# A change to a kernel

A Trainium2 kernel in raw Bass. Each change is traced through the code before it is run; then its result is given, and at the end why.

## The inputs

From the reference program:

~~~python
kernel_name = 'mk_xattn_ffn_d1_seqx_r4_7d5f06'
~~~

The reference program's inputs, by name, type and shape:

~~~text
x: float32 [32, 256, 256]
ctx_1024: float32 [32, 256, 256]
mask_BxS2_bf0: bool [32, 256]
L0_xattn_Wq: float32 [256, 1024]
L0_xattn_Wk: float32 [256, 1024]
L0_xattn_Wv: float32 [256, 1024]
L0_xattn_Wo: float32 [1024, 256]
L0_xattn_bo: float32 [256]
L0_ffn_router_w: float32 [32, 256]
L0_ffn_router_b: float32 [32]
L0_ffn_weights1: float32 [32, 256, 64]
L0_ffn_bias1: float32 [32, 64]
L0_ffn_weights2: float32 [32, 64, 256]
L0_ffn_bias2: float32 [32, 256]
~~~

## The kernel

This version passes the check below. Parts that the changes do not touch are left out, as marked.

~~~python
import numpy as np
import concourse.bass as bass
import concourse.mybir as mybir
F32 = mybir.dt.float32
F32R = mybir.dt.float32r
BF16 = mybir.dt.bfloat16
I32 = mybir.dt.int32
U32 = mybir.dt.uint32
U8 = mybir.dt.uint8
ALU = mybir.AluOpType
ACT = mybir.ActivationFunctionType
AX = mybir.AxisListType
B, N, D, H, DH = 32, 256, 256, 16, 64
INNER = H * DH
E, FH_ = 32, 64
PAIRS = H // 2
STEPS = B * PAIRS
TOK = B * N
PAGE = 128
PAGES = (TOK - (E - 1) + PAGE - 1) // PAGE + (E - 1)
ROW = 260
C_MEAN, C_RSTD, C_ID, C_EXP = 256, 257, 258, 259
GRP = 5
NRT, NFX, NFO = 24, 4, 8
NFH = 3
NGRP = PAGES // GRP
ROUND = 1.5 * 2.0 ** 23 * PAGE
WARM = 18
PG = 15
FLT_MAX = float(np.finfo(np.float32).max)
EPS = 1e-5
ITEMS = [("v", 1, 0), ("xT", 0, 1), ("v", 2, 0), ("v", 3, 0), None, ("v", 0, 1), ("x2T", 0, -1), ("lg", 0, -1)]
AHEAD = 3
SLOTS = 4
NXR = 3
FIRST, LAST = -13, STEPS + 20
def items_of(i):
    row, k = i // PAIRS, i % PAIRS
    out = []
    if 0 <= i + AHEAD < STEPS:
        out.append(("qk", (i + AHEAD) // PAIRS, (i + AHEAD) % PAIRS))
    if ITEMS[k]:
        kind, idx, ahead = ITEMS[k]
        out.append((kind, row + ahead, idx))
    return [it for it in out if 0 <= it[1] < B]
def attention_ffn_kernel(nc, x, ctx, mask, wq, wk, wv, wo, bo, rwt, rb, w1, w2, b1, out):
    from contextlib import ExitStack
    x_v = x.rearrange("b (t p) d -> b p t d", p=128)
    c_v = ctx.rearrange("b (c p) n -> b p c n", p=128)
    out_v = out.rearrange("b n d -> (b n) d")
    order = [it for i in range(FIRST, LAST) for it in items_of(i)]
    seq = {it: n for n, it in enumerate(order)}
    with ExitStack() as c:
        def sb(name, shape, dt=F32):
            return c.enter_context(nc.sbuf_tensor(name, shape, dt))
        def sem(name):
            return c.enter_context(nc.semaphore(name))
        pages = nc.dram_tensor("pages", [PAGES * PAGE, ROW], F32, kind="Internal").ap()
        pages_g = pages.rearrange("(g p) c -> p g c", p=128)
        with nc.sbuf_tensor("wqkv", [128, 6, 2, INNER], F32R) as WW:
            W = {n: [WW[:, 2 * k + part, :, :] for part in range(2)] for k, n in enumerate("qkv")}
        EW = sb("ew", [128, E, 128 + D])
        WO = (sb("woh", [128, PAIRS, D], F32R), sb("wol", [128, PAIRS, D], F32R))
        RWT = sb("rwt", [128, 2, E])
        RB = sb("rb", [128, 2, E])
        BO = sb("bo", [128, 2, D])
        ident = sb("ident", [128, 128])
        tri = sb("tri", [128, 128], BF16)
        ones = sb("ones", [128, 128], BF16)
# ... lines 70 to 72 left out
        onesf = sb("onesf", [128, E])
        pre = sb("pre", [128, ROW])
        X = sb("x", [128, 2, 2, D])
        CT = sb("ct", [128, 2, 2, N])
        XBO = sb("xbo", [128, 2, 2, D])
        XH = sb("xh", [128, 2, D])
        XT = (sb("xth", [128, 2, 2, N], F32R), sb("xtl", [128, 2, 2, N], F32R))
        CTT = (sb("ctth", [128, 2, 2, N], F32R), sb("cttl", [128, 2, 2, N], F32R))
        QK = sb("qk", [128, SLOTS, 4, N], F32R)
        QK2 = sb("qk2", [128, SLOTS, 2, 2, N], F32R)
        KD = sb("kd", [128, SLOTS, 2, N], F32R)
        V = sb("v", [128, 2, 2, INNER])
        PBT = sb("pbt", [128, 2, 2, 2, 386])
        PB, PT = PBT[:, 0, :, :, :], PBT[:, 1, :, :, :]
        OT = (sb("oth", [128, 2, N], F32R), sb("otl", [128, 2, N], F32R))
        MK = sb("mk", [128, 2, N], U8)
        MF = sb("mf", [128, N])
        MN = sb("mn", [128, N])
        M = sb("m", [128, 2, 384])
        DG = sb("dg", [128, 2, 128])
# ... lines 93 to 98 left out
        XR = sb("xr", [128, NXR, 2, ROW])
        XX = sb("xx", [128, 2, 2, D])
        XH2, X2T = XX[:, 0, :, :], XX[:, 1, :, :]
        LG = sb("lg", [128, 2, E])
# ... lines 103 to 105 left out
        OH = sb("oh", [128, 2, E], BF16)
        RK = sb("rk", [128, 2, E])
# ... lines 108 to 115 left out
        pbt_flat = PBT[:, :, :, :, :].rearrange("p k a h n -> p (k a h n)")
        ct_flat = CT[:, :, :, :].rearrange("p a c n -> p (a c n)")
        x_flat = X[:, :, :, :].rearrange("p a t d -> p (a t d)")
        xbo_flat = XBO[:, :, :, :].rearrange("p a t d -> p (a t d)")
        xr_flat = XR[:, :, :, :].rearrange("p a t c -> p (a t c)")
        xx_flat = XX[:, :, :, :].rearrange("p a t d -> p (a t d)")
        def parts(a, n, count, at=0):
            return [a[:, at + j * n:at + (j + 1) * n] for j in range(count)]
        RT = parts(v_flat, ROW, 15) + parts(pbt_flat, ROW, NRT - 15)
        FX = parts(xx_flat, D, 4)
        FXT, FHT, FH = parts(x_flat, D, 2), parts(x_flat, 128, NFH, 2 * D), parts(ct_flat, FH_, NFH)
        B1 = xbo_flat[:, 0:E]
        FO = [MF[:, :], MN[:, :], DG[:, :, :].rearrange("p j n -> p (j n)")] + parts(M[:, :, :].rearrange("p j n -> p (j n)"), D, 3) + parts(XH[:, :, :].rearrange("p t d -> p (t d)"), D, 2)
        PIECES = [("q", 0, 128), ("k", 0, 128), ("q", 128, 512), ("k", 128, 512), ("v", 0, 512), ("q", 512, 1024), ("k", 512, 1024),
                  ("v", 512, 1024), ("o", 0, D)]
        STG = [v_flat[:, 0:256], v_flat[:, 256:512], v_flat[:, 512:1280], v_flat[:, 1280:2048], pbt_flat[:, 0:1024], xr_flat[:, 0:1024],
               xx_flat[:, :], pbt_flat[:, 1544:2568], v_flat[:, 2048:4096]]
        def piece(k, part):
            n, c0, c1 = PIECES[k]
            w = WO if n == "o" else W[n]
            return STG[k].rearrange("p (c n) -> p c n", c=PAIRS if n == "o" else 2), w[part][:, :, c0:c1]
        PS = c.enter_context(nc.psum_tensor("ps", [128, 8, 512], F32))
        B_S, B_PT, B_O, B_WO, B_IT = 0, 2, 4, 5, 6
        B_H, B_Y, B_U = 2, 4, 6
        SCORES = ((B_S + 1, 0, 1, 1), (B_S, 0, 0, 0), (B_S, 128, 1, 0), (B_S, N, 0, 1))
        RKP = PS[:, B_O, 320:320 + 3 * E]
        l_w = [sem(f"l_w{k}") for k in range(len(PIECES))]
        l_qk = [sem(f"l_qk{j}") for j in range(SLOTS)]
        l_c = [sem(f"l_c{j}") for j in range(5)]
        l_x, l_ct, l_mk = ([sem(f"{n}{j}") for j in range(2)] for n in ("l_x", "l_ct", "l_mk"))
        l_pre = [sem(f"l_pre{j}") for j in range(NGRP)]
        w_lo = [sem(f"w_lo{k}") for k in range(len(PIECES))]
        p_s, p_it, p_pt, p_pv, p_wo, p_rk = (sem(n) for n in ("p_s", "p_it", "p_pt", "p_pv", "p_wo", "p_rk"))
        a_w, a_ex, a_pt, a_oh, a_xt, a_ct, a_qk, a_v, a_x2t = (
            sem(n) for n in ("a_w", "a_ex", "a_pt", "a_oh", "a_xt", "a_ct", "a_qk", "a_v", "a_x2t"))
        (v_c, v_mx, v_rc, v_pn, v_ol, v_xt, v_st, v_xh, v_dg, v_x2, v_s2, v_xh2, v_lg, v_oh, v_cn, v_pg, v_ad, v_t, v_ql, v_fx, v_m8, v_mi, v_ex) = (
            sem(n) for n in ("v_c", "v_mx", "v_rc", "v_pn", "v_ol", "v_xt", "v_st", "v_xh", "v_dg", "v_x2", "v_s2", "v_xh2",
                             "v_lg", "v_oh", "v_cn", "v_pg", "v_ad", "v_t", "v_ql", "v_fx", "v_m8", "v_mi", "v_ex"))
        g_c, g_rs, g_xb, g_m, g_r2, g_id, g_t, g_kd, g_ct = (
            sem(n) for n in ("g_c", "g_rs", "g_xb", "g_m", "g_r2", "g_id", "g_t", "g_kd", "g_ct"))
        g_sc = [[sem(f"g_sc{j}{t}") for t in range(2)] for j in range(NXR)]
        f_rt = [sem(f"f_rt{j}") for j in range(NRT)]
        f_w = [sem(f"f_w{j}") for j in range(3)]
        f_o = [sem(f"f_o{j}") for j in range(NFO)]
        fv_x, fp_t, fa_t, fp_h, fa_h, fp_u, fa_u, fp_y, fv_o, fv_1 = (
            sem(n) for n in ("fv_x", "fp_t", "fa_t", "fp_h", "fa_h", "fp_u", "fa_u", "fp_y", "fv_o", "fv_1"))
        def waiter(eng):
            seen = {}
            def need(s, n):
                if n > seen.get(s.name, 0):
                    seen[s.name] = n
                    eng.wait_ge(s, n)
            return need
        def evacuated(n):
            if n < 0:
                return []
            kind, b, idx = order[n]
            return {"xT": [(a_xt, b + 1), (v_xt, b + 1)], "qk": [(a_qk, PAIRS * b + idx + 1), (v_ql, PAIRS * b + idx + 1)], "v": [(a_v, 4 * b + idx + 1)],
                    "x2T": [(a_x2t, b + 1)], "lg": [(v_lg, b + 1)]}[kind]
        def flat(a):
            return a.rearrange("p c n -> p (c n)")
        def bank_of(it):
            return B_IT + seq[it] % 2
        def jobs(i, k):
            b, r = divmod(i - k, PAIRS)
            return b if r == 0 and 0 <= b < B else None
        SPLITS = {-8: (0, 1), -7: (2,), -6: (3,), -4: (4,), -2: (5,), -1: (6,), 0: (7,), 1: (8,)}
        DVE_SPLITS = 5
        K_ST1, K_RS1, K_XH = -11, -9, -8
        K_LOAD, K_CT, K_M, K_DG, K_XB = -16, -7, -6, -4, -3
        K_X2, K_RS2, K_XH2, K_LG, K_RK, K_PG, K_ADDR = 11, 12, 13, 15, 18, 19, 22
        def split_low(eng, need, k):
            need(a_w, k + 1)
            src, hi = piece(k, 0)
            eng.tensor_tensor(piece(k, 1)[1], src, hi.bitcast(F32), ALU.subtract).then_inc(w_lo[k], 1)
        def expert_of(eng, need, j):
            need(f_rt[j % NRT], 16 * (j // NRT + 1))
            return eng.value_load(RT[j % NRT][0:1, C_EXP:C_EXP + 1].bitcast(I32), min_val=0, max_val=E - 1)
        block = c.enter_context(nc.Block())
        @block.sync
        def _(sp):
            need = waiter(sp)
            def load(b, first=None):
                j = b % 2
                if b >= 2:
                    need(v_xh, 2 * (b - 1))
                    need(g_xb, b - 1)
                sp.dma_start(X[:, j, :, :], x_v[b]).then_inc(l_x[j], 16)
                if b >= 2:
                    need(g_ct, b - 1)
                sp.dma_start(CT[:, j, :, :], c_v[b]).then_inc(l_ct[j], 16)
                if b >= 2:
                    need(g_m, 4 * (b - 1))
                if first:
                    for k in range(5):
                        first(k)
                sp.dma_start(MK[:, j, :], mask[b].partition_broadcast(128)).then_inc(l_mk[j], 16)
            def spread(i):
                j = i % SLOTS
                need(g_kd, 1)
                need(v_ql, i + 1)
                need(p_s, 2 * (i - SLOTS + 1))
                for h in range(2):
                    own, other = slice(64 * h, 64 * h + 64), slice(64 - 64 * h, 128 - 64 * h)
                    sp.dma_start(QK2[own, j, h, :, :].bitcast(F32), QK[own, j, 0:2, :].bitcast(F32)).then_inc(l_qk[j], 16)
                    sp.dma_start(QK2[other, j, h, :, :].bitcast(F32), QK[own, j, 0:4:3, :].bitcast(F32)).then_inc(l_qk[j], 16)
                    sp.dma_start(KD[own, j, :, 128 * h:128 * h + 128].bitcast(F32), QK[own, j, 1:4:2, 0:128].bitcast(F32)).then_inc(l_qk[j], 16)
            def weights(k):
                n, c0, c1 = PIECES[k]
                src = {"q": wq, "k": wk, "v": wv, "o": wo}[n].rearrange("(c p) n -> p c n", p=128)
                sp.dma_start(piece(k, 0)[0], src[:, :, c0:c1]).then_inc(l_w[k], 16)
            load(0, weights)
            sp.dma_start(BO[:, 0, :], bo.partition_broadcast(128)).then_inc(l_c[0], 16)
            sp.dma_start(BO[:, 1, :], bo.partition_broadcast(128)).then_inc(l_c[1], 16)
            for k in range(5, 8):
                weights(k)
            load(1)
            weights(8)
            sp.dma_start(RWT[:, :, :], rwt.rearrange("(c p) e -> p c e", p=128)).then_inc(l_c[2], 16)
            sp.dma_start(RB[:, 0, :], rb.partition_broadcast(128)).then_inc(l_c[3], 16)
            sp.dma_start(RB[:, 1, :], rb.partition_broadcast(128)).then_inc(l_c[4], 16)
            need(g_c, 2)
            for i in range(FIRST, LAST):
                if 0 <= i + AHEAD < STEPS:
                    spread(i + AHEAD)
                b = jobs(i, K_LOAD)
                if b is not None and b >= 2:
                    load(b)
                if 0 <= i < NGRP:
                    sp.dma_start(pages_g[:, GRP * i:GRP * i + GRP, :],
                                 pre[:, :].unsqueeze(1).to_broadcast([128, GRP, ROW])).then_inc(l_pre[i], 16)
            need(p_it, max(seq[("qk", B - 1, PAIRS - 1)], seq[("v", B - 1, 3)]) + 1)
            sp.dma_start(EW[:, :, 0:128], w1).then_inc(f_w[0], 16)
            sp.dma_start(EW[0:FH_ + 1, :, 128:128 + D], w2).then_inc(f_w[1], 16)
            need(v_x2, B)
            sp.dma_start(B1[0:FH_, :], b1).then_inc(f_w[2], 16)
            for j in range(NXR):
                for t in range(2):
                    need(g_sc[j][t], 16 * len(range(j, B, NXR)))
            need(p_pv, STEPS)
            for j in range(PAGES):
                if j >= NRT:
                    need(fv_o, j - NRT + 1)
                    need(f_o[(j - NRT) % NFO], 16 * ((j - NRT) // NFO + 1))
                sp.dma_start(RT[j % NRT], pages[j * PAGE:j * PAGE + PAGE, :]).then_inc(f_rt[j % NRT], 16)
            for j in range(NFO):
                need(f_o[j], 16 * len(range(j, PAGES, NFO)))
        @block.tensor
        def _(pe):
            need = waiter(pe)
            need(v_c, 1)
            for _ in range(WARM):
                pe.matmul(PS[:, B_S, :], ones[:, :], ones[:, :].unsqueeze(1).to_broadcast([128, 4, 128]), start=True, stop=True)
            need(g_c, 13)
            def product(dst, stat, mov, first, last):
                (sh, sl), (mh, ml) = stat, mov
                pe.matmul(dst, sh, mh, start=first, stop=False)
                pe.matmul(dst, sh, ml, start=False, stop=False)
                return pe.matmul(dst, sl, mh, start=False, stop=last)
            def item(it):
                kind, b, idx = it
                n = seq[it]
                j = b % 2
                bank = PS[:, bank_of(it), :]
                for s, v in evacuated(n - 2):
                    need(s, v)
                if kind == "xT":
                    need(v_xh, 2 * (b + 1))
                    for ch in range(2):
                        for t in range(2):
                            ins = pe.transpose(bank[:, ch * 256 + t * 128:ch * 256 + t * 128 + 128],
# ... lines 287 to 310 left out
                elif kind == "lg":
                    need(l_c[2], 16)
                    need(a_x2t, b + 1)
                    for t in range(2):
                        for ch in range(2):
                            ins = pe.matmul(bank[:, t * E:t * E + E], X2T[:, ch, t * 128:t * 128 + 128], RWT[:, ch, :],
                                            start=ch == 0, stop=ch == 1)
                ins.then_inc(p_it, 1)
            def scores(i):
                j = i % SLOTS
                need(l_qk[j], 96 * (i // SLOTS + 1))
                need(v_mx, 4 * i)
                def second(h, dst):
                    r = slice(64 * h, 64 * h + 64)
                    pe.matmul(dst, QK2[:, j, h, 0, 128:N], QK2[:, j, h, 1, :], start=True, stop=False)
                    return pe.matmul(dst, QK[r, j, 2, 128:N], QK[r, j, 1, :], start=False, stop=True)
                second(1, PS[:, B_S + 1, 0:N]).then_inc(p_s, 1)
                for n, (q, k) in enumerate(((0, 0), (0, 1), (2, 0))):
                    pe.matmul(PS[:, B_S, 0:N], QK[:, j, q, 0:128], KD[:, j, k, :], start=n == 0, stop=n == 2)
                second(0, PS[:, B_S, N:2 * N]).then_inc(p_s, 1)
            def transposes(i):
                for h in range(2):
                    need(v_pn, 4 * i + 3 + h)
                    need(a_pt, 2 * (i - 1) + h + 1)
                    for k in range(3):
                        ins = pe.transpose(PS[:, B_PT + h, k * 128 + k // 2:k * 128 + k // 2 + 128],
                                           PB[:, i % 2, h, k * 128:k * 128 + 128], ident[:, :])
                    ins.then_inc(p_pt, 1)
            def ranks_of(b):
                i = min(PAIRS * b + K_RK - 2, STEPS)
                need(v_oh, 2 * (b + 1))
                need(a_oh, i)
                need(v_ol, i)
                pe.matmul(RKP[:, 0:E], tri[:, :], OH[:, 0, :], start=True, stop=True)
                pe.matmul(RKP[:, E:2 * E], tri[:, :], OH[:, 1, :], start=True, stop=False)
                pe.matmul(RKP[:, E:2 * E], ones[:, :], OH[:, 0, :], start=False, stop=True)
                pe.matmul(RKP[:, 2 * E:3 * E], ones[:, :], OH[:, 0, :], start=True, stop=False)
                pe.matmul(RKP[:, 2 * E:3 * E], ones[:, :], OH[:, 1, :], start=False, stop=True).then_inc(p_rk, 1)
            def values(i):
                b, p = divmod(i, PAIRS)
# ... lines 351 to 357 left out
                for k in range(2):
                    for h in range(2):
                        col = (2 * p + h) * 64
                        ins = pe.matmul(PS[64 * h:64 * h + 64, B_O, 128 * k:N + 1], V[:, j, k, col:col + 64],
                                        PT[:, i % 2, h, 257 * k:257 + 129 * k], start=k == 0, stop=k == 1)
                ins.then_inc(p_pv, 1)
            def project(i):
                b, p = divmod(i, PAIRS)
# ... lines 366 to 370 left out
                for t in range(2):
# ... lines 372 to 375 left out
                    ins = pe.matmul(dst, ol, wh, start=False, stop=p == PAIRS - 1, skip_group_check=True)
                ins.then_inc(p_wo, 1)
            for i in range(FIRST, LAST):
                its = items_of(i)
# ... lines 380 to 396 left out
                if 0 <= i - 3 < STEPS:
                    project(i - 3)
            def f_transposes(j):
                need(fv_x, j + 1)
                if j < 2:
                    need(v_mx, 4 * STEPS)
                need(fa_t, j - 1)
                for ch in range(2):
                    ins = pe.transpose(PS[:, j % 2, ch * 128:ch * 128 + 128], FX[j % NFX][:, ch * 128:ch * 128 + 128], ident[:, :])
                ins.then_inc(fp_t, 1)
            experts = {}
            def weights(j, rows, cols):
                return EW[rows, bass.ds(experts[j], 1), cols].rearrange("p e n -> p (e n)")
            def f_hidden(j):
                need(fa_t, j + 1)
                need(fa_h, j - 1)
                for k in range(2):
                    need(f_w[k], 16)
                for ch in range(2):
                    ins = pe.matmul(PS[:, B_H + j % 2, 0:FH_], FXT[j % 2][:, ch * 128:ch * 128 + 128],
                                    weights(j, slice(0, 128), slice(ch * FH_, ch * FH_ + FH_)), start=ch == 0, stop=ch == 1)
                ins.then_inc(fp_h, 1)
            def f_turn(j):
                need(fa_h, j + 1)
                need(fa_u, j - 1)
                pe.transpose(PS[0:FH_, B_U + j % 2, 0:128], FH[j % NFH], ident[:, :]).then_inc(fp_u, 1)
            def f_out(j):
                need(fa_u, j + 1)
                need(fv_o, j - 1)
                ins = pe.matmul(PS[:, B_Y + j % 2, 0:D], FHT[j % NFH][0:FH_ + 1, :], weights(j, slice(0, FH_ + 1), slice(128, 128 + D)),
                                start=True, stop=True)
                ins.then_inc(fp_y, 1)
            def keep_warm(n):
                need(v_mx, 4 * STEPS)
                for _ in range(n):
                    pe.matmul(PS[:, B_S, :], XT[0][:, 0, 0, 0:128], XT[0][:, 0, :, :], start=True, stop=True)
            keep_warm(28)
            need(a_pt, 2 * STEPS)
            need(a_oh, STEPS)
            need(v_ol, STEPS)
            need(v_x2, B)
            need(fv_1, NFH)
            for j in range(PAGES + 3):
                if j < PAGES:
                    experts[j] = expert_of(pe, need, j)
                for k, job in enumerate((f_transposes, f_hidden, f_turn, f_out)):
                    if 0 <= j - k < PAGES:
                        job(j - k)
        @block.scalar
        def _(act):
            need = waiter(act)
            def split(k):
                need(l_w[k], 16)
                src, hi = piece(k, 0)
                act.copy(hi, src).then_inc(a_w, 1)
            def evacuate(it):
                kind, b, idx = it
                if kind == "lg":
                    return
                j = b % 2
                bank = PS[:, bank_of(it), :]
                need(p_it, seq[it] + 1)
                if kind == "xT":
                    act.copy(XT[0][:, j, :, :].rearrange("p c n -> p (c n)"), bank).then_inc(a_xt, 1)
                elif kind == "qk":
                    i = PAIRS * b + idx
                    need(p_s, 2 * (i - SLOTS + 1))
                    act.copy(QK[:, i % SLOTS, 0:2, :].rearrange("p s n -> p (s n)"), bank).then_inc(a_qk, 1)
                elif kind == "v":
                    for k in range(4) if b == 0 else (8,):
                        need(w_lo[k], 1)
                    t, half = idx % 2, idx // 2
                    act.copy(V[:, j, t, half * 512:half * 512 + 512], bank).then_inc(a_v, 1)
                else:
                    act.copy(X2T[:, :, :].rearrange("p c n -> p (c n)"), bank).then_inc(a_x2t, 1)
            def context_high(b):
                need(l_ct[b % 2], 16 * (b // 2 + 1))
                if b >= 2:
                    need(p_it, max(seq[("qk", b - 2, PAIRS - 1)], seq[("v", b - 2, 3)]) + 1)
                act.copy(flat(CTT[0][:, b % 2, :, :]), flat(CT[:, b % 2, :, :])).then_inc(a_ct, 1)
            for i in range(FIRST, LAST):
                its = items_of(i)
# ... lines 479 to 483 left out
                if 0 <= i - 3 < STEPS:
                    k = i - 3
                    need(v_fx, k + 1)
                    need(p_wo, k - 1)
                    act.copy(OT[0][:, k % 2, :], PS[:, B_O, 0:N]).then_inc(a_oh, 1)
                if 0 <= i < STEPS:
                    for n, (_bank, _at, h, qb) in enumerate(SCORES):
                        q = 2 * h + qb
                        need(v_mx, 4 * i + n + 1)
                        need(v_rc, 3 * (i - 1))
                        buf = PB[:, i % 2, h, qb * 128:128 + 256 * qb]
                        act.activation(buf, buf, ACT.Exp, bias=nm[:, i % 2, q:q + 1], scale=-1.0,
                                       accum_out=sm[:, i % 2, q:q + 1]).then_inc(a_ex, 1)
                if 0 <= i - 1 < STEPS:
                    k = i - 1
                    for h in range(2):
                        need(p_pt, 2 * k + h + 1)
                        need(p_pv, k - 1)
                        need(w_lo[7], 1)
                        act.copy(PT[:, k % 2, h, 0:385], PS[:, B_PT + h, 0:385]).then_inc(a_pt, 1)
                for it in its:
                    evacuate(it)
            def f_h(j):
                need(fp_h, j + 1)
                need(fp_u, j - NFH + 1)
                act.copy(FH[j % NFH], PS[:, B_H + j % 2, 0:FH_]).then_inc(fa_h, 1)
            def f_turned(j):
                need(fp_u, j + 1)
                need(fp_y, j - NFH + 1)
                need(f_w[2], 16)
                act.activation(FHT[j % NFH][0:FH_, :], PS[0:FH_, B_U + j % 2, 0:128], ACT.Relu, scale=1.0,
                               bias=B1[0:FH_, bass.ds(experts[j], 1)]).then_inc(fa_u, 1)
            def f_xt(j):
                need(fp_t, j + 1)
                need(fp_h, j - 1)
                act.copy(FXT[j % 2], PS[:, j % 2, 0:D]).then_inc(fa_t, 1)
            need(p_it, len(order))
            need(fv_1, NFH)
            experts = {}
            for j in range(PAGES + 2):
                if j < PAGES:
                    experts[j] = expert_of(act, need, j)
                for k, job in enumerate((f_xt, f_h, f_turned)):
                    if 0 <= j - k < PAGES:
                        job(j - k)
        @block.vector
        def _(dve):
            need = waiter(dve)
            at = [0]
            def chain(ins):
                at[0] += 1
                ins.then_inc(v_t, 1)
                need(v_t, at[0])
            dve.memset(ones[:, :], 1.0).then_inc(v_c, 1)
            dve.memset(cnt[:, :, :], 0.0).then_inc(v_c, 1)
            dve.memset(incl[:, :, :], 0.0).then_inc(v_c, 1)
            dve.memset(PS[:, B_PT:B_PT + 2, 256:257], 0.0).then_inc(v_c, 1)
            def qk_low(it):
                i = PAIRS * it[1] + it[2]
                need(a_qk, i + 1)
                dve.tensor_tensor(QK[:, i % SLOTS, 2:4, :].rearrange("p s n -> p (s n)"), PS[:, bank_of(it), :],
                                  QK[:, i % SLOTS, 0:2, :].rearrange("p s n -> p (s n)").bitcast(F32), ALU.subtract).then_inc(v_ql, 1)
            def x_low(it):
                b = it[1]
                hi, lo = [flat(t[:, b % 2, :, :]) for t in XT]
                need(a_xt, b + 1)
                dve.tensor_tensor(lo, PS[:, bank_of(it), :], hi.bitcast(F32), ALU.subtract).then_inc(v_xt, 1)
            def stats1(b, t):
                need(l_x[b % 2], 16 * (b // 2 + 1))
                need(g_rs, 2 * b)
                need(v_st, 4 * b)
                need(v_xh, 2 * b)
                dve.bn_stats(st1[:, t, :], X[:, b % 2, t, :]).then_inc(v_st, 1)
            def moments1(b):
                for t in range(2):
                    need(v_st, 4 * b + t + 1)
                    dve.bn_aggr(mv1[:, t, :], st1[:, t, :]).then_inc(v_st, 1)
            def norm1(b):
                need(g_rs, 2 * (b + 1))
                need(v_st, 4 * (b + 1))
                if b >= 1:
                    need(p_it, seq[("xT", b - 1, 0)] + 1)
                for t in range(2):
                    dve.tensor_scalar(XH[:, t, :], X[:, b % 2, t, :], mv1[:, t, 0:1], rs1[:, t:t + 1],
                                      ALU.subtract, ALU.mult).then_inc(v_xh, 1)
# ... lines 569 to 605 left out
            def mean_rows(k):
                need(p_pv, k + 1)
                need(v_dg, 3 * (k // PAIRS + 1))
                dve.scalar_tensor_tensor(PS[:, B_O, 0:128], DG[:, k // PAIRS % 2, :], PS[:, B_O, N:N + 1], PS[:, B_O, 0:128],
                                         ALU.mult, ALU.add).then_inc(v_fx, 1)
            def o_low(k):
                need(a_oh, k + 1)
                dve.tensor_tensor(OT[1][:, k % 2, :], PS[:, B_O, 0:N], OT[0][:, k % 2, :].bitcast(F32), ALU.subtract).then_inc(v_ol, 1)
            def residual(b):
                j = b % NXR
                need(p_wo, PAIRS * (b + 1))
                need(g_xb, b + 1)
                for t in range(2):
                    need(g_sc[j][t], 16 * (b // NXR))
                need(w_lo[5], 1)
                dve.tensor_tensor(XR[:, j, :, 0:D], PS[:, B_WO, :].rearrange("p (t d) -> p t d", t=2), XBO[:, b % 2, :, :],
                                  ALU.add).then_inc(v_x2, 1)
            def stats2(b):
                need(v_x2, b + 1)
                need(v_s2, 4 * b)
                for t in range(2):
                    dve.bn_stats(st2[:, t, :], XR[:, b % NXR, t, 0:D]).then_inc(v_s2, 1)
            def moments2(b):
                for t in range(2):
                    need(v_s2, 4 * b + t + 1)
                    dve.bn_aggr(XR[:, b % NXR, t, C_MEAN:C_RSTD + 1], st2[:, t, :]).then_inc(v_s2, 1)
            def norm2(b):
                j = b % NXR
                need(g_r2, 2 * (b + 1))
                need(v_s2, 4 * (b + 1))
                if b >= 1:
                    need(p_it, seq[("x2T", b - 1, 0)] + 1)
                need(w_lo[6], 1)
                for t in range(2):
                    dve.tensor_scalar(XH2[:, t, :], XR[:, j, t, 0:D], XR[:, j, t, C_MEAN:C_MEAN + 1], XR[:, j, t, C_RSTD:C_RSTD + 1],
                                      ALU.subtract, ALU.mult).then_inc(v_xh2, 1)
            def logits(b):
                it = ("lg", b, 0)
                need(p_it, seq[it] + 1)
                need(l_c[3], 16)
                need(l_c[4], 16)
                need(v_mi, 2 * b)
                dve.tensor_tensor(LG[:, :, :], PS[:, bank_of(it), 0:2 * E].rearrange("p (t e) -> p t e", t=2), RB[:, :, :],
                                  ALU.add).then_inc(v_lg, 1)
            def greatest(b):
                need(v_lg, b + 1)
                for t in range(2):
                    dve.max(mx8[:, t, :], LG[:, t, :]).then_inc(v_m8, 1)
            def expert(b):
                need(v_m8, 2 * (b + 1))
                need(v_ex, 2 * b)
                for t in range(2):
                    dve.max_index(ix8[:, t, :], mx8[:, t, :], LG[:, t, :]).then_inc(v_mi, 1)
            def expert_out(b):
                need(v_mi, 2 * (b + 1))
                need(v_oh, 2 * b)
                dve.tensor_copy(ixf[:, :], ix8[:, :, 0]).then_inc(v_ex, 1)
                dve.tensor_copy(XR[:, b % NXR, :, C_EXP].bitcast(I32), ix8[:, :, 0]).then_inc(v_ex, 1)
            def one_hot(b):
                need(v_ex, 2 * (b + 1))
                need(v_ad, b)
                need(p_rk, b)
                for t in range(2):
                    dve.tensor_scalar(OH[:, t, :], iota[:, :], ixf[:, t:t + 1], None, ALU.is_equal).then_inc(v_oh, 1)
            def ranks(b):
                need(p_rk, b + 1)
                need(p_pv, min(PAIRS * b + K_RK - 1, STEPS))
                need(v_cn, 2 * b)
                need(v_pg, PG * b)
                old, new = cnt[:, b % 2, :], cnt[:, (b + 1) % 2, :]
                dve.tensor_tensor(RK[:, :, :], RKP[:, 0:2 * E].rearrange("p (t e) -> p t e", t=2),
                                  old.unsqueeze(1).to_broadcast([128, 2, E]), ALU.add).then_inc(v_cn, 1)
                dve.tensor_tensor(new, RKP[:, 2 * E:3 * E], old, ALU.add).then_inc(v_cn, 1)
            def paged(b, k):
                need(v_pg, PG * b + k)
            def two(a):
                return a[:, :].unsqueeze(1).to_broadcast([128, 2, E])
            def new_rows(b):
                need(v_cn, 2 * b + 2)
                paged(b, 0)
                dve.scalar_tensor_tensor(pg_d[:, :], cnt[:, (b + 1) % 2, :], (PAGE - 1) / 2, lim[:, :], ALU.add, ALU.subtract).then_inc(v_pg, 1)
                dve.tensor_tensor(pg_g[:, :, :], RK[:, :, :], two(lim), ALU.is_ge).then_inc(v_pg, 1)
                dve.tensor_tensor(pg_a0[:, :, :], RK[:, :, :], two(off), ALU.add).then_inc(v_pg, 1)
            def new_pages(b):
                paged(b, 1)
                dve.tensor_scalar(need_t[:, :], pg_d[:, :], ROUND, ROUND, ALU.add, ALU.subtract).then_inc(v_pg, 1)
            def hand_out(b):
                paged(b, 4)
                dve.tensor_tensor_scan(incl[:, b % 2, :], onesf[:, :], need_t[:, :], incl[:, (b + 1) % 2, E - 1:E], ALU.mult, ALU.add).then_inc(v_pg, 1)
                dve.tensor_tensor(pg_nl[:, :], need_t[:, :], lo[:, :], ALU.add).then_inc(v_pg, 1)
            def shift(b):
                paged(b, 6)
                dve.tensor_tensor(pg_D[:, :], incl[:, b % 2, :], pg_nl[:, :], ALU.subtract).then_inc(v_pg, 1)
            def moved(b):
                paged(b, 7)
                dve.tensor_tensor(pg_gd[:, :, :], pg_g[:, :, :], two(pg_D), ALU.mult).then_inc(v_pg, 1)
            def place(b):
                paged(b, 8)
                dve.tensor_tensor(pg_a[:, :, :], pg_a0[:, :, :], pg_gd[:, :, :], ALU.add).then_inc(v_pg, 1)
            def select(b):
                paged(b, 9)
                for t in range(2):
                    dve.tensor_tensor_reduce(out=pg_s[:, t, :], in0=OH[:, t, :], in1=pg_a[:, t, :], scale=1.0, scalar=0.0,
                                             op0=ALU.mult, op1=ALU.add, accum_out=adr[:, t:t + 1]).then_inc(v_pg, 1)
            def addresses(b):
                paged(b, 11)
                if b >= 2:
                    for t in range(2):
                        need(g_sc[(b - 2) % NXR][t], 16 * ((b - 2) // NXR + 1))
                dve.tensor_copy(adri[:, b % 2, :], adr[:, :]).then_inc(v_ad, 1)
                dve.scalar_tensor_tensor(pg_nD[:, :], need_t[:, :], 0.0, pg_D[:, :], ALU.is_gt, ALU.mult).then_inc(v_pg, 1)
                dve.tensor_tensor(lim[:, :], lim[:, :], need_t[:, :], ALU.add).then_inc(v_pg, 1)
            def update(b):
                paged(b, 12)
                dve.tensor_tensor(off[:, :], off[:, :], pg_nD[:, :], ALU.add).then_inc(v_pg, 1)
                dve.tensor_tensor(lo[:, :], pg_nl[:, :], pg_nD[:, :], ALU.add).then_inc(v_pg, 1)
            need(g_c, 13)
            need(v_c, 4)
            FIRSTLY = ((K_PG, ranks),)
            EARLY = ((K_ST1 + 2, moments1), (K_XH, norm1), (K_DG, degenerate),
                     (K_X2, residual), (K_X2 + 1, moments2), (K_XH2, norm2), (K_LG + 1, greatest), (K_LG + 2, expert_out),
                     (K_PG, new_rows), (K_PG + 1, hand_out), (K_PG + 2, moved), (K_PG + 3, select), (K_PG + 4, update))
            LATE = ((K_ST1, lambda b: stats1(b, 0)), (K_ST1 + 1, lambda b: stats1(b, 1)),
                    (K_X2, stats2), (K_LG, logits), (K_LG + 1, expert), (K_LG + 2, one_hot),
                    (K_PG, new_pages), (K_PG + 1, shift), (K_PG + 2, place), (K_PG + 3, addresses))
            def run_jobs(i, todo):
                for k, job in todo:
                    b = jobs(i, k)
                    if b is not None:
                        job(b)
# ... lines 736 to 759 left out
            def f_norm(j):
                need(f_rt[j % NRT], 16 * (j // NRT + 1))
                need(fp_t, j - NFX + 1)
                r = RT[j % NRT]
                dve.tensor_scalar(FX[j % NFX], r[:, 0:D], r[:, C_MEAN:C_MEAN + 1], r[:, C_RSTD:C_RSTD + 1],
                                  ALU.subtract, ALU.mult).then_inc(fv_x, 1)
            def f_final(j):
                need(fp_y, j + 1)
                need(f_o[j % NFO], 16 * (j // NFO))
                dve.scalar_tensor_tensor(FO[j % NFO], PS[:, B_Y + j % 2, 0:D], 0.0, RT[j % NRT][:, 0:D],
                                         ALU.max, ALU.add).then_inc(fv_o, 1)
            need(p_pv, STEPS)
            for k in range(NFH):
                dve.memset(FHT[k][FH_:FH_ + 1, :], 1.0).then_inc(fv_1, 1)
            for j in range(-NFX + 1, PAGES + 3):
                if 0 <= j + NFX - 1 < PAGES:
                    f_norm(j + NFX - 1)
                if 0 <= j - 3 < PAGES:
                    f_final(j - 3)
        @block.gpsimd
        def _(gp):
            need = waiter(gp)
            at = [0]
            def chain(ins):
                at[0] += 1
                ins.then_inc(g_t, 1)
                need(g_t, at[0])
            done = [0]
            def const(ins):
                done[0] += 1
                ins.then_inc(g_c, 1)
                need(g_c, done[0])
            const(gp.memset(pre[:, :], 0.0))
            const(gp.memset(pre[:, C_ID:C_ID + 1].bitcast(I32), TOK))
            const(gp.memset(ident[:, :], 1.0))
            const(gp.affine_select(ident[:, :], ident[:, :], [[-1, 128]], ALU.is_equal, 0.0, base=0, channel_multiplier=1))
            const(gp.memset(tri[:, :], 1.0))
            const(gp.affine_select(tri[:, :], tri[:, :], [[1, 128]], ALU.is_gt, 0.0, base=0, channel_multiplier=-1))
# ... lines 798 to 804 left out
            def rstd1(b):
                need(v_st, 4 * (b + 1))
                need(v_xh, 2 * b)
                chain(gp.tensor_scalar(ve1[:, :], mv1[:, :, 1], EPS, None, ALU.add))
                gp.tensor_tensor(rs1[:, :], ve1[:, :], mhalf[:, :], ALU.pow).then_inc(g_rs, 2)
                need(g_rs, 2 * (b + 1))
            def context_low(b):
                hi, lo = [flat(t[:, b % 2, :, :]) for t in CTT]
                need(a_ct, b + 1)
                gp.tensor_tensor(lo, flat(CT[:, b % 2, :, :]), hi.bitcast(F32), ALU.subtract).then_inc(g_ct, 1)
            def x_bias(b):
                need(l_c[0], 16)
                need(l_c[1], 16)
                need(l_x[b % 2], 16 * (b // 2 + 1))
                need(v_x2, b - 1)
                gp.tensor_tensor(XBO[:, b % 2, :, :], X[:, b % 2, :, :], BO[:, :, :], ALU.add).then_inc(g_xb, 1)
# ... lines 821 to 834 left out
            def rstd2(b):
                j = b % NXR
                need(v_s2, 4 * (b + 1))
                gp.tensor_scalar(ve2[:, :], XR[:, j, :, C_RSTD], EPS, None, ALU.add).then_inc(g_r2, 1)
                need(g_r2, 2 * b + 1)
                gp.tensor_tensor(XR[:, j, :, C_RSTD], ve2[:, :], mhalf[:, :], ALU.pow).then_inc(g_r2, 1)
                gp.iota(XR[:, j, :, C_ID].bitcast(I32), [[128, 2]], base=N * b, channel_multiplier=1).then_inc(g_id, 1)
            def dispatch(b):
                need(v_ad, b + 1)
                need(g_id, b + 1)
                for g in range(NGRP):
                    need(l_pre[g], 16)
                for t in range(2):
                    gp.indirect_dma_start(pages[:, :], bass.IndirectOffsetOnAxis(adri[:, b % 2, t:t + 1], 0), XR[:, b % NXR, t, :], None,
                                          bounds_check=PAGES * PAGE - 1, oob_is_err=False).then_inc(g_sc[b % NXR][t], 16)
            for i in range(FIRST, LAST):
                if i == K_M:
                    gp.memset(KD[:, :, :, :].bitcast(F32), 0.0).then_inc(g_kd, 1)
                for k in SPLITS.get(i, ()):
                    if k >= DVE_SPLITS:
                        split_low(gp, need, k)
                for k, job in ((K_RS1, rstd1), (K_CT, context_low), (K_M, mask_tile), (K_XB, x_bias), (K_RS2, rstd2), (K_ADDR, dispatch)):
                    b = jobs(i, k)
                    if b is not None:
                        job(b)
            for j in range(PAGES):
                need(fv_o, j + 1)
                gp.indirect_dma_start(out_v, bass.IndirectOffsetOnAxis(RT[j % NRT][:, C_ID:C_ID + 1].bitcast(I32), 0), FO[j % NFO], None,
                                      bounds_check=TOK - 1, oob_is_err=False).then_inc(f_o[j % NFO], 16)
_OUTS = [((B, N, D), "float32")]
def kernel(x, ctx_1024, mask_BxS2_bf0, L0_xattn_Wq, L0_xattn_Wk, L0_xattn_Wv, L0_xattn_Wo, L0_xattn_bo, L0_ffn_router_w,
           L0_ffn_router_b, L0_ffn_weights1, L0_ffn_bias1, L0_ffn_weights2, L0_ffn_bias2):
    import numpy as _np
    import concourse.bacc as _bacc
    from concourse import mybir as _mybir
    from concourse.bass_utils import run_bass_kernel_spmd as _run
    w1 = _np.asarray(L0_ffn_weights1).reshape(E, 2, 128, FH_).transpose(2, 0, 1, 3).reshape(128, E, 2 * FH_)
    w2 = _np.concatenate([_np.asarray(L0_ffn_weights2), _np.asarray(L0_ffn_bias2)[:, None, :]], 1).transpose(1, 0, 2)
    given = {"x": x, "ctx": _np.asarray(ctx_1024).transpose(0, 2, 1), "mask": mask_BxS2_bf0, "wq": L0_xattn_Wq, "wk": L0_xattn_Wk,
             "wv": L0_xattn_Wv, "wo": L0_xattn_Wo, "bo": L0_xattn_bo, "rwt": _np.asarray(L0_ffn_router_w).T,
             "rb": L0_ffn_router_b, "w1": w1, "w2": w2, "b1": _np.asarray(L0_ffn_bias1).T}
    nc = _bacc.Bacc("TRN2", target_bir_lowering=False, num_devices=1)
    arrays, args = {}, []
    for name, a in given.items():
        a = _np.ascontiguousarray(a)
        arrays[f"in_{name}_dram"] = a
        args.append(nc.dram_tensor(f"in_{name}_dram", a.shape, _mybir.dt.from_np(a.dtype), kind="ExternalInput").ap())
    for i, (shape, dtype) in enumerate(_OUTS):
        args.append(nc.dram_tensor(f"out_{i}_dram", shape, _mybir.dt.from_np(_np.dtype(dtype)), kind="ExternalOutput").ap())
    attention_ffn_kernel(nc, *args)
    r = _run(nc, [arrays], core_ids=[0])
    return r.results[0]["out_0_dram"]
~~~

## The check

Each version is built for the chip and then run in the instruction-level simulator with its race detector on. The run must end, and the outputs must be finite and agree with the reference within bounds. A version can fail by a data race, a semaphore race, a deadlock, NaN or inf, wrong values, a read of memory that it has not written, or a refusal by the build. The simulator fills memory that was never written with NaN and refuses most reads of bytes that still belong to an earlier tile.

## Change 1, to the kernel above

~~~diff
--- before.py
+++ after.py
@@ -21,11 +21,13 @@
 ROW = 260
 C_MEAN, C_RSTD, C_ID, C_EXP = 256, 257, 258, 259
 GRP = 5
-NRT, NFX, NFO = 24, 4, 8
+NRT, NFW, NFX, NFO = 24, 12, 4, 8
+LEAD = 10
+WCOL = 129
 NFH = 3
 NGRP = PAGES // GRP
 ROUND = 1.5 * 2.0 ** 23 * PAGE
-WARM = 18
+WARM = 15
 PG = 15
 FLT_MAX = float(np.finfo(np.float32).max)
 EPS = 1e-5
@@ -43,7 +45,7 @@
         kind, idx, ahead = ITEMS[k]
         out.append((kind, row + ahead, idx))
     return [it for it in out if 0 <= it[1] < B]
-def attention_ffn_kernel(nc, x, ctx, mask, wq, wk, wv, wo, bo, rwt, rb, w1, w2, b1, out):
+def attention_ffn_kernel(nc, x, ctx, mask, wq, wk, wv, wo, bo, rwt, rb, w1, w2, out):
     from contextlib import ExitStack
     x_v = x.rearrange("b (t p) d -> b p t d", p=128)
     c_v = ctx.rearrange("b (c p) n -> b p c n", p=128)
@@ -59,7 +61,7 @@
         pages_g = pages.rearrange("(g p) c -> p g c", p=128)
         with nc.sbuf_tensor("wqkv", [128, 6, 2, INNER], F32R) as WW:
             W = {n: [WW[:, 2 * k + part, :, :] for part in range(2)] for k, n in enumerate("qkv")}
-        EW = sb("ew", [128, E, 128 + D])
+        W2 = sb("w2", [128, 6 * 2 * INNER])[:, 0:E * D].rearrange("p (e n) -> p e n", e=E)
         WO = (sb("woh", [128, PAIRS, D], F32R), sb("wol", [128, PAIRS, D], F32R))
         RWT = sb("rwt", [128, 2, E])
         RB = sb("rb", [128, 2, E])
@@ -123,8 +125,8 @@
             return [a[:, at + j * n:at + (j + 1) * n] for j in range(count)]
         RT = parts(v_flat, ROW, 15) + parts(pbt_flat, ROW, NRT - 15)
         FX = parts(xx_flat, D, 4)
-        FXT, FHT, FH = parts(x_flat, D, 2), parts(x_flat, 128, NFH, 2 * D), parts(ct_flat, FH_, NFH)
-        B1 = xbo_flat[:, 0:E]
+        FXT, FHT = parts(x_flat, D, 2), parts(x_flat, 128, NFH, 2 * D)
+        FW = parts(xr_flat, WCOL, NFW)
         FO = [MF[:, :], MN[:, :], DG[:, :, :].rearrange("p j n -> p (j n)")] + parts(M[:, :, :].rearrange("p j n -> p (j n)"), D, 3) + parts(XH[:, :, :].rearrange("p t d -> p (t d)"), D, 2)
         PIECES = [("q", 0, 128), ("k", 0, 128), ("q", 128, 512), ("k", 128, 512), ("v", 0, 512), ("q", 512, 1024), ("k", 512, 1024),
                   ("v", 512, 1024), ("o", 0, D)]
@@ -136,14 +138,14 @@
             return STG[k].rearrange("p (c n) -> p c n", c=PAIRS if n == "o" else 2), w[part][:, :, c0:c1]
         PS = c.enter_context(nc.psum_tensor("ps", [128, 8, 512], F32))
         B_S, B_PT, B_O, B_WO, B_IT = 0, 2, 4, 5, 6
-        B_H, B_Y, B_U = 2, 4, 6
+        B_H, B_Y = 2, 4
         SCORES = ((B_S + 1, 0, 1, 1), (B_S, 0, 0, 0), (B_S, 128, 1, 0), (B_S, N, 0, 1))
         RKP = PS[:, B_O, 320:320 + 3 * E]
         l_w = [sem(f"l_w{k}") for k in range(len(PIECES))]
         l_qk = [sem(f"l_qk{j}") for j in range(SLOTS)]
         l_c = [sem(f"l_c{j}") for j in range(5)]
         l_x, l_ct, l_mk = ([sem(f"{n}{j}") for j in range(2)] for n in ("l_x", "l_ct", "l_mk"))
-        l_pre = [sem(f"l_pre{j}") for j in range(NGRP)]
+        l_pre = sem("l_pre")
         w_lo = [sem(f"w_lo{k}") for k in range(len(PIECES))]
         p_s, p_it, p_pt, p_pv, p_wo, p_rk = (sem(n) for n in ("p_s", "p_it", "p_pt", "p_pv", "p_wo", "p_rk"))
         a_w, a_ex, a_pt, a_oh, a_xt, a_ct, a_qk, a_v, a_x2t = (
@@ -155,10 +157,11 @@
             sem(n) for n in ("g_c", "g_rs", "g_xb", "g_m", "g_r2", "g_id", "g_t", "g_kd", "g_ct"))
         g_sc = [[sem(f"g_sc{j}{t}") for t in range(2)] for j in range(NXR)]
         f_rt = [sem(f"f_rt{j}") for j in range(NRT)]
-        f_w = [sem(f"f_w{j}") for j in range(3)]
+        f_w = [sem(f"f_w{j}") for j in range(NFW)]
+        f_ew = sem("f_ew")
         f_o = [sem(f"f_o{j}") for j in range(NFO)]
-        fv_x, fp_t, fa_t, fp_h, fa_h, fp_u, fa_u, fp_y, fv_o, fv_1 = (
-            sem(n) for n in ("fv_x", "fp_t", "fa_t", "fp_h", "fa_h", "fp_u", "fa_u", "fp_y", "fv_o", "fv_1"))
+        fv_x, fp_t, fa_t, fp_h, fa_h, fp_y, fv_o, fv_1 = (
+            sem(n) for n in ("fv_x", "fp_t", "fa_t", "fp_h", "fa_h", "fp_y", "fv_o", "fv_1"))
         def waiter(eng):
             seen = {}
             def need(s, n):
@@ -182,7 +185,7 @@
         SPLITS = {-8: (0, 1), -7: (2,), -6: (3,), -4: (4,), -2: (5,), -1: (6,), 0: (7,), 1: (8,)}
         DVE_SPLITS = 5
         K_ST1, K_RS1, K_XH = -11, -9, -8
-        K_LOAD, K_CT, K_M, K_DG, K_XB = -16, -7, -6, -4, -3
+        K_LOAD, K_CT, K_M, K_DG, K_XB = -16, -8, -6, -1, -3
         K_X2, K_RS2, K_XH2, K_LG, K_RK, K_PG, K_ADDR = 11, 12, 13, 15, 18, 19, 22
         def split_low(eng, need, k):
             need(a_w, k + 1)
@@ -243,21 +246,27 @@
                     load(b)
                 if 0 <= i < NGRP:
                     sp.dma_start(pages_g[:, GRP * i:GRP * i + GRP, :],
-                                 pre[:, :].unsqueeze(1).to_broadcast([128, GRP, ROW])).then_inc(l_pre[i], 16)
+                                 pre[:, :].unsqueeze(1).to_broadcast([128, GRP, ROW])).then_inc(l_pre, 16)
             need(p_it, max(seq[("qk", B - 1, PAIRS - 1)], seq[("v", B - 1, 3)]) + 1)
-            sp.dma_start(EW[:, :, 0:128], w1).then_inc(f_w[0], 16)
-            sp.dma_start(EW[0:FH_ + 1, :, 128:128 + D], w2).then_inc(f_w[1], 16)
-            need(v_x2, B)
-            sp.dma_start(B1[0:FH_, :], b1).then_inc(f_w[2], 16)
+            sp.dma_start(W2[0:FH_ + 1, :, :], w2).then_inc(f_ew, 16)
             for j in range(NXR):
                 for t in range(2):
                     need(g_sc[j][t], 16 * len(range(j, B, NXR)))
             need(p_pv, STEPS)
-            for j in range(PAGES):
+            def rows(j):
                 if j >= NRT:
                     need(fv_o, j - NRT + 1)
                     need(f_o[(j - NRT) % NFO], 16 * ((j - NRT) // NFO + 1))
                 sp.dma_start(RT[j % NRT], pages[j * PAGE:j * PAGE + PAGE, :]).then_inc(f_rt[j % NRT], 16)
+            for j in range(LEAD):
+                rows(j)
+            for j in range(PAGES):
+                if j + LEAD < PAGES:
+                    rows(j + LEAD)
+                e = expert_of(sp, need, j)
+                need(fp_h, j - NFW + 1)
+                need(fa_h, j - NFW + 1)
+                sp.dma_start(FW[j % NFW], w1[bass.ds(e, 1), :, :]).then_inc(f_w[j % NFW], 16)
             for j in range(NFO):
                 need(f_o[j], 16 * len(range(j, PAGES, NFO)))
         @block.tensor
@@ -405,27 +414,20 @@
                     ins = pe.transpose(PS[:, j % 2, ch * 128:ch * 128 + 128], FX[j % NFX][:, ch * 128:ch * 128 + 128], ident[:, :])
                 ins.then_inc(fp_t, 1)
             experts = {}
-            def weights(j, rows, cols):
-                return EW[rows, bass.ds(experts[j], 1), cols].rearrange("p e n -> p (e n)")
             def f_hidden(j):
                 need(fa_t, j + 1)
+                need(f_w[j % NFW], 16 * (j // NFW + 1))
                 need(fa_h, j - 1)
-                for k in range(2):
-                    need(f_w[k], 16)
                 for ch in range(2):
-                    ins = pe.matmul(PS[:, B_H + j % 2, 0:FH_], FXT[j % 2][:, ch * 128:ch * 128 + 128],
-                                    weights(j, slice(0, 128), slice(ch * FH_, ch * FH_ + FH_)), start=ch == 0, stop=ch == 1)
+                    ins = pe.matmul(PS[0:FH_, B_H + j % 2, 0:128], FW[j % NFW][:, ch * FH_:ch * FH_ + FH_],
+                                    FXT[j % 2][:, ch * 128:ch * 128 + 128], start=ch == 0, stop=ch == 1)
                 ins.then_inc(fp_h, 1)
-            def f_turn(j):
+            def f_out(j):
+                need(f_ew, 16)
                 need(fa_h, j + 1)
-                need(fa_u, j - 1)
-                pe.transpose(PS[0:FH_, B_U + j % 2, 0:128], FH[j % NFH], ident[:, :]).then_inc(fp_u, 1)
-            def f_out(j):
-                need(fa_u, j + 1)
                 need(fv_o, j - 1)
-                ins = pe.matmul(PS[:, B_Y + j % 2, 0:D], FHT[j % NFH][0:FH_ + 1, :], weights(j, slice(0, FH_ + 1), slice(128, 128 + D)),
-                                start=True, stop=True)
-                ins.then_inc(fp_y, 1)
+                pe.matmul(PS[:, B_Y + j % 2, 0:D], FHT[j % NFH][0:FH_ + 1, :],
+                          W2[0:FH_ + 1, bass.ds(experts[j], 1), :].rearrange("p e n -> p (e n)"), start=True, stop=True).then_inc(fp_y, 1)
             def keep_warm(n):
                 need(v_mx, 4 * STEPS)
                 for _ in range(n):
@@ -436,10 +438,10 @@
             need(v_ol, STEPS)
             need(v_x2, B)
             need(fv_1, NFH)
-            for j in range(PAGES + 3):
+            for j in range(PAGES + 2):
                 if j < PAGES:
                     experts[j] = expert_of(pe, need, j)
-                for k, job in enumerate((f_transposes, f_hidden, f_turn, f_out)):
+                for k, job in enumerate((f_transposes, f_hidden, f_out)):
                     if 0 <= j - k < PAGES:
                         job(j - k)
         @block.scalar
@@ -503,27 +505,19 @@
                         act.copy(PT[:, k % 2, h, 0:385], PS[:, B_PT + h, 0:385]).then_inc(a_pt, 1)
                 for it in its:
                     evacuate(it)
-            def f_h(j):
+            def f_relu(j):
                 need(fp_h, j + 1)
-                need(fp_u, j - NFH + 1)
-                act.copy(FH[j % NFH], PS[:, B_H + j % 2, 0:FH_]).then_inc(fa_h, 1)
-            def f_turned(j):
-                need(fp_u, j + 1)
                 need(fp_y, j - NFH + 1)
-                need(f_w[2], 16)
-                act.activation(FHT[j % NFH][0:FH_, :], PS[0:FH_, B_U + j % 2, 0:128], ACT.Relu, scale=1.0,
-                               bias=B1[0:FH_, bass.ds(experts[j], 1)]).then_inc(fa_u, 1)
+                act.activation(FHT[j % NFH][0:FH_, :], PS[0:FH_, B_H + j % 2, 0:128], ACT.Relu, scale=1.0,
+                               bias=FW[j % NFW][0:FH_, WCOL - 1:WCOL]).then_inc(fa_h, 1)
             def f_xt(j):
                 need(fp_t, j + 1)
                 need(fp_h, j - 1)
                 act.copy(FXT[j % 2], PS[:, j % 2, 0:D]).then_inc(fa_t, 1)
             need(p_it, len(order))
             need(fv_1, NFH)
-            experts = {}
-            for j in range(PAGES + 2):
-                if j < PAGES:
-                    experts[j] = expert_of(act, need, j)
-                for k, job in enumerate((f_xt, f_h, f_turned)):
+            for j in range(PAGES + 1):
+                for k, job in enumerate((f_xt, f_relu)):
                     if 0 <= j - k < PAGES:
                         job(j - k)
         @block.vector
@@ -771,11 +765,11 @@
             need(p_pv, STEPS)
             for k in range(NFH):
                 dve.memset(FHT[k][FH_:FH_ + 1, :], 1.0).then_inc(fv_1, 1)
-            for j in range(-NFX + 1, PAGES + 3):
+            for j in range(-NFX + 1, PAGES + 2):
                 if 0 <= j + NFX - 1 < PAGES:
                     f_norm(j + NFX - 1)
-                if 0 <= j - 3 < PAGES:
-                    f_final(j - 3)
+                if 0 <= j - 2 < PAGES:
+                    f_final(j - 2)
         @block.gpsimd
         def _(gp):
             need = waiter(gp)
@@ -842,8 +836,7 @@
             def dispatch(b):
                 need(v_ad, b + 1)
                 need(g_id, b + 1)
-                for g in range(NGRP):
-                    need(l_pre[g], 16)
+                need(l_pre, 16 * NGRP)
                 for t in range(2):
                     gp.indirect_dma_start(pages[:, :], bass.IndirectOffsetOnAxis(adri[:, b % 2, t:t + 1], 0), XR[:, b % NXR, t, :], None,
                                           bounds_check=PAGES * PAGE - 1, oob_is_err=False).then_inc(g_sc[b % NXR][t], 16)
@@ -868,11 +861,13 @@
     import concourse.bacc as _bacc
     from concourse import mybir as _mybir
     from concourse.bass_utils import run_bass_kernel_spmd as _run
-    w1 = _np.asarray(L0_ffn_weights1).reshape(E, 2, 128, FH_).transpose(2, 0, 1, 3).reshape(128, E, 2 * FH_)
+    w1 = _np.zeros((E, 128, WCOL), _np.float32)
+    w1[:, :, 0:2 * FH_] = _np.asarray(L0_ffn_weights1).reshape(E, 2, 128, FH_).transpose(0, 2, 1, 3).reshape(E, 128, 2 * FH_)
+    w1[:, 0:FH_, WCOL - 1] = _np.asarray(L0_ffn_bias1)
     w2 = _np.concatenate([_np.asarray(L0_ffn_weights2), _np.asarray(L0_ffn_bias2)[:, None, :]], 1).transpose(1, 0, 2)
     given = {"x": x, "ctx": _np.asarray(ctx_1024).transpose(0, 2, 1), "mask": mask_BxS2_bf0, "wq": L0_xattn_Wq, "wk": L0_xattn_Wk,
              "wv": L0_xattn_Wv, "wo": L0_xattn_Wo, "bo": L0_xattn_bo, "rwt": _np.asarray(L0_ffn_router_w).T,
-             "rb": L0_ffn_router_b, "w1": w1, "w2": w2, "b1": _np.asarray(L0_ffn_bias1).T}
+             "rb": L0_ffn_router_b, "w1": w1, "w2": w2}
     nc = _bacc.Bacc("TRN2", target_bir_lowering=False, num_devices=1)
     arrays, args = {}, []
     for name, a in given.items():
~~~

### Trace

1. Hunks in order.
 - Constants: `NFW`=12, `LEAD`=10, `WCOL`=129, `WARM` 18 to 15.
 - Signature: `b1` is dropped.
 - `EW` becomes `W2`, a view of a 12288-element tensor.
 - `FH` and `B1` are dropped; `FW` is cut from `xr_flat`.
 - Banks: `B_U` (6, 7) is dropped.
 - Semaphores: `l_pre` goes from 19 to 1, `f_w` from 3 to 12, `f_ew` is new, and `fp_u`, `fa_u` are gone.
 - `K_CT` -7 to -8, `K_DG` -4 to -1.
 - SP: `W2` load, `rows` with a lead, an expert register, and a `w1` DMA per page. The wait `need(v_x2, B)` is gone there.
 - PE: `f_hidden` swaps its operands, `f_turn` is removed, `f_out` reads `W2`.
 - ACT: `f_relu` replaces `f_h` and `f_turned`.
 - DVE: `f_final` trails by 2 instead of 3.
 - gp: `dispatch` waits for one `l_pre` total.
 - Host: `w1` is packed as [32, 128, 129].

2. Space. The old `EW` was 32 x 384 = 12288 floats per partition. The new tensor is 6 x 2 x 1024 = 12288 floats, so later addresses do not move. The view needs 32 x 256 = 8192 of them. `FW` ends at 12 x 129 = 1548, within the 3 x 2 x 260 = 1560 floats of `xr_flat`. Both fit.

3. Does the `W2` load overwrite projection weights still in use? It covers the first four 2048-float parts of the old `wqkv` bytes. SP first runs `need(p_it, max(seq[("qk", B - 1, PAIRS - 1)], seq[("v", B - 1, 3)]) + 1)`. The skill's TensorE page states that matmuls complete in program order, so that count covers every earlier projection. Afterwards `keep_warm` reads `XT`, not the weights. PE reads `W2` only after `need(f_ew, 16)`, which one DMA meets in full, and row 64 arrives with the 65-row transfer. Closed.

4. `l_pre`: PAGES = (8192 - 31 + 127)//128 + 31 = 64 + 31 = 95, so NGRP = 19. Nineteen DMAs may be in flight on one semaphore. Could a partial mix meet the wait? The only wait is `need(l_pre, 16 * NGRP)` = 304, the sum of all increments, so no subset reaches it. The DMA page's warning on a shared semaphore concerns intermediate values, and none is used. SP issues these at i = 0..18 and the first `dispatch` is at i = 22.

5. `K_CT` = -8. For b = 0, gp reaches `context_low` at i = -8 and waits `a_ct` 1. ACT's call is in the omitted 479 to 483; `context_high` needs `l_ct[0]`, loaded before the weights. For b = 2, i = 8: `context_high` needs qk(0,7), issued at i = 4, and v(0,3), at i = 3. Both precede i = 8, so there is no cycle. The first consumer, qk(b,0), is at 8b-3. The overwrite of the low half of `CTT` is ordered by `a_ct`, behind the same `p_it` wait.

6. `K_DG` = -1. `degenerate(0)` now runs at i = -1, `degenerate(31)` at 247. `mean_rows(8b)` waits `v_dg` 3(b+1) and follows score step 8b, so the producer comes earlier on DVE. `DG` alternates by row, and `DG[b%2]` was last used in row b-2. The mask tile is made at 8b-6 and the next at 8b+2, on either side of 8b-1. The waits inside `degenerate` and `mask_tile` are left out; nothing printed makes the shift circular.

7. Are the `FW` bytes free at the first `w1` DMA? They are `XR`. SP waits each `g_sc[j][t]` at 16 x len(range(j, 32, 3)), the total of all scatters. `dispatch(31)` waited `v_ad` and `g_id`, and `v_ad` follows `norm2` through x2T, logits and ranks. So readers and writers of `XR` are done. The removed `need(v_x2, B)` guarded `B1` in `xbo_flat`, which has no new writer, and `residual` precedes dispatch anyway.

8. The `FW` ring. Page 0: `rows(0..9)`, `rows(10)`, the expert from RT[0] after `f_rt[0]` >= 16, then FW[0]. Page 12 reuses slot 0: `need(fp_h, 1)` and `need(fa_h, 1)`, so page 0's matmul and its bias read are done. Page 94 uses slot 10 and waits for 83 on both, which covers page 82. `f_hidden` waits `16 * (j // NFW + 1)`: page 12 waits 32. The page 12 DMA is issued only after `fp_h` 1, itself after `f_w[0]` 16, so two DMAs never share one `f_w` in flight.

9. Is the bias column ordered for ACT, which has no `f_w` wait? `f_relu` waits `fp_h` j+1, carried by a matmul that PE issued after the full `f_w` count. The bias lies in the same DMA. Closed by `need(fp_h, j + 1)`.

10. RT ring with the lead. At j = 14 SP calls `rows(24)`: `need(fv_o, 1)` and `f_o[0]` 16. Page 0 needs FW[0] and, behind `f_hidden(1)` on PE, FW[1], both issued long before. At j = 84, `rows(94)` needs `fv_o` 71, page 70, also issued. The register read of RT[j] precedes any overwrite on SP: `rows(j+24)` comes 14 trips later. PE's read precedes `fp_y`, hence `fv_o`. `DVE` norms only 3 pages ahead, under the lead of 10.

11. Pipeline cycle? PE trip j: transposes j, hidden j-1, out j-2. ACT trip j: xt j, relu j-1. `f_out(j-2)` wants `fa_h` j-1, relu of page j-2 on ACT trip j-1, which needs transposes j-1 and hidden j-2 on PE trip j-1. `f_relu(3)` wants `fp_y` 1, and out 0 is on PE trip 2. DVE trip j norms j+3 after `fp_t` j, then finals j-2. The last trips: PE 96 outs 94, ACT 95 relus 94, DVE 96 finals 94. No cycle.

12. Banks. `f_hidden` writes banks 2 and 3; page j waits `fa_h` j-1, so page j-2 was read. `f_out` uses 4 and 5 with `fv_o` j-1. `f_transposes` uses 0 and 1 with `fa_t` j-1. PE first waits `a_pt`, `a_oh`, `v_ol` and `v_x2` in full. Each bank's group starts with start=True and closes before the next group there.

13. Arithmetic. The stationary operand FW [128, 64] and moving FXT [128, 128] give [64, 128], hidden by token, accumulated over ch. The packing puts feature ch x 128 + p at row p, column ch x 64 + n. The bias sits per hidden unit on partitions 0..63, column 128, which is where ACT reads it. FHT row 64 stays 1.0, since `f_relu` writes rows 0..63 only. Unused pages carry expert 0 from the zeroed `pre`.

14. Legality. All matmul operands are fp32 in SBUF; the output is 64 partitions from 0. `FHT` fits: 512 + 3 x 128 = 896 of 1024. The DMA pairs FW [128, 129] with `w1[bass.ds(e, 1), :, :]`, [1, 128, 129]: equal element counts, row-major order equal, but a leading size-1 dimension extra. Whether the builder wants equal ranks is not in the printed code and the Trainium skill does not say. The register on SP is also a new use of `value_load`; SP's sequencer issues DMAs and waits on `f_rt` first.

15. Weighing. No printed wait is missing and no ring is short. The riskiest new access is the per-page `FW` DMA over `XR` bytes, closed by the `g_sc` totals and by `need(fp_h, j - NFW + 1)` with `need(fa_h, j - NFW + 1)`. What remains is a build refusal over the extra dimension, and the unseen bodies touched by `K_DG`. The forecast is a pass.

Verdict before the run: it passes the check (chance of passing: 83 in 100).

### Result

The version passed the check.

## Why change 1 passed

A near version failed with a data race:

~~~text
RaceCondition: Single-core race (core 0)
WRITE(woh) without proper synchronization with prior op READ(wqkv) which is Pool instruction #32, but this WRITE is only synchronized with Pool instructions through #26.
Prior Instruction I-35715 :  PL TensorTensor wait:S[a_w]>=8 out=[dt.float32r@wqkv_set+10752:[[12288, 128], [1024, 2], [1, 512]]] in=[dt.float32@pbt_set+1544:[[3088, 128], [1, 1024]], dt.float32@wqkv_set+8704:[[12288, 128], [1024, 2], [1, 512]]] op=AluOpType.subtract  update:S[w_lo7]++1
Current Instruction I-20045 : ACT TensorCopy wait:S[l_w8]>=16 out=[dt.float32r@woh_set:[[2048, 128], [1, 2048]]] in=[dt.float32@v_set+2048:[[4096, 128], [1, 2048]]]  update:S[a_w]++1
~~~

From that version to this one:

~~~diff
--- before.py
+++ after.py
@@ -62,5 +62,5 @@
         with nc.sbuf_tensor("wqkv", [128, 6, 2, INNER], F32R) as WW:
             W = {n: [WW[:, 2 * k + part, :, :] for part in range(2)] for k, n in enumerate("qkv")}
-        W2 = sb("w2", [128, E, D])
+        W2 = sb("w2", [128, 6 * 2 * INNER])[:, 0:E * D].rearrange("p (e n) -> p e n", e=E)
         WO = (sb("woh", [128, PAIRS, D], F32R), sb("wol", [128, PAIRS, D], F32R))
         RWT = sb("rwt", [128, 2, E])
~~~

The fragile place is the size of the tensor that follows `wqkv`. `with nc.sbuf_tensor("wqkv", [128, 6, 2, INNER], F32R) as WW:` closes at once, so its bytes are free for the next tensors while `W` still uses them. The code shows this rule and the message confirms it.

`wqkv` is 6 x 2 x 1024 = 12288 floats per partition. The old `EW` was 32 x 384 = 12288 and covered it exactly. `W2 = sb("w2", [128, 6 * 2 * INNER])[:, 0:E * D]` still reserves 12288, though only 8192 are used. So `woh` and `wol` begin past the projection weights.

In the near version `W2` held 32 x 256 = 8192 floats, so the 2048 floats of `woh` fell on offsets 8192 to 10239, the high part of `v`. The message names that pair: Pool reads `wqkv_set+8704` (8192 + 512) for `w_lo7`, while ACT copies into `woh_set` after only `l_w8` >= 16. Nothing orders these two. By the same sum `wol` would cover 10240 to 12287, the low part of `v`; the message does not name it.

The late `w2` load into the shared bytes is ordered by SP's `p_it` wait for the last `qk` and `v` items.

On a chip. No chip run of this version is shown, and a pass in the simulator leaves that open.

The trace in hindsight. The forecast was right. Step 2 decided it: 12288 floats before and after, so later addresses do not move; step 3 closed the reuse of the first 8192. Neither said that a smaller `W2` would put `woh` and `wol` on live `v` weights, and step 15 ranked the `FW` DMA as riskiest instead. Step 5 left ACT's call of `context_high`, and step 6 the bodies of `degenerate` and `mask_tile`, to left-out lines. The pass settles for this checker the extra size-1 dimension and SP's `value_load` doubted in step 14, and the moved `K_CT` and `K_DG`.

To carry over. When a tensor laid over a released but still used allocation is shrunk, compare its reserved size with the old one in bytes, and find which later tensors would slide onto the live part.
